# A change to a kernel

A Trainium2 kernel in raw Bass. Each change is traced through the code before it is run; then its result is given, and at the end why.

## The inputs

From the reference program:

~~~python
kernel_name = 'mk_flamingo_gated_d1_seqx_r2_9a2bf4'
~~~

The reference program's inputs, by name, type and shape:

~~~text
x: float32 [2, 2048, 512]
ctx_512: float32 [2, 128, 256]
g_xattn: float32 [1]
g_ffn: float32 [1]
L0_xattn_Wq: float32 [512, 512]
L0_xattn_bq: float32 [512]
L0_xattn_Wk: float32 [256, 512]
L0_xattn_bk: float32 [512]
L0_xattn_Wv: float32 [256, 512]
L0_xattn_bv: float32 [512]
L0_xattn_Wo: float32 [512, 512]
L0_xattn_bo: float32 [512]
L0_ffn_ln_gamma: float32 [512]
L0_ffn_ln_beta: float32 [512]
L0_ffn_router_w: float32 [8, 512]
L0_ffn_w12: float32 [8, 4096, 512]
L0_ffn_w3: float32 [8, 512, 2048]
~~~

## The kernel

This version passes the check below. Parts that the changes do not touch are left out, as marked.

~~~python
import concourse.bass as bass
from concourse import mybir
from contextlib import ExitStack
def flamingo_gated_layer(
    nc: bass.Bass,
    x: bass.AP,
    ctx_img: bass.AP,
    g_xattn: bass.AP,
    g_ffn: bass.AP,
    Wq: bass.AP,
    bq: bass.AP,
    Wk: bass.AP,
# ... lines 13 to 22 left out
):
# ... lines 24 to 28 left out
    P = 128
    B, S, D = x.shape
    LKV, DI = ctx_img.shape[1], ctx_img.shape[2]
    H = 16
    DK = D // H
    SCALE = float(DK) ** -0.5
    E, NCH, _, WCOLS = w_moe.shape
# ... lines 36 to 40 left out
    KD = D // P
    KI = DI // P
    HG = H // KD
    TB = 2 * P
    NB = T // TB
    NBB = NB // B
# ... lines 47 to 49 left out
    ROW = D + 8
# ... lines 51 to 54 left out
    with ExitStack() as whole:
        def sem(name):
            return whole.enter_context(nc.semaphore(name))
        stepped = {name: sem(f"stepped_{name}") for name in ("pool", "dve", "sp")}
# ... lines 59 to 61 left out
        ident = whole.enter_context(nc.sbuf_tensor("ident", [P, P], fp32))
        counts = whole.enter_context(nc.sbuf_tensor("counts", [1, E], i32))
        staged = whole.enter_context(nc.sbuf_tensor("staged", [P, 2 * H * LKV], fp32))
        early_hi, early_lo = (whole.enter_context(nc.sbuf_tensor(f"early_{h}", [P, KD, HG * LKV], f32r)) for h in ("hi", "lo"))
        later_hi, later_lo = (whole.enter_context(nc.sbuf_tensor(f"later_{h}", [P, H, P], f32r)) for h in ("hi", "lo"))
        bank = [whole.enter_context(nc.psum_tensor(f"bank{i}", [P, 512], fp32)) for i in range(8)]
# ... lines 68 to 72 left out
        raw_loaded = [sem(f"raw_loaded{i}") for i in range(2)]
        w_hi, w_lo = sem("w_hi"), sem("w_lo")
# ... lines 75 to 85 left out
        with ExitStack() as stage:
            def sb(name, shape, dt=fp32):
                return stage.enter_context(nc.sbuf_tensor(name, shape, dt))
# ... lines 89 to 94 left out
            gates = sb("gates", [P, 2])
            bqT = sb("bqT", [P, KD])
            bkT = sb("bkT", [P, KD])
            bv_row = sb("bv_row", [1, D])
            gamma_b = sb("gamma_b", [P, D])
            beta_b = sb("beta_b", [P, D])
            gbo_b = sb("gbo_b", [P, D])
            rwT = sb("rwT", [P, KD, E])
            wq_hi, wq_lo = (sb(f"wq_{h}", [P, KD, D], f32r) for h in ("hi", "lo"))
            wo_hi, wo_lo = (sb(f"wo_{h}", [P, KD, D], f32r) for h in ("hi", "lo"))
            k_hi, k_lo = ([t] + [sb(f"k_{h}{b}", [P, KD, HG * LKV], f32r) for b in range(1, B)]
# ... lines 106 to 110 left out
            probs = staged[:, :].rearrange("p (a h t) -> p a h t", a=2, h=H)
            pT = sb("pT", [P, H, TB])
            aT_hi, aT_lo = (sb(f"aT_{h}", [P, KD, TB], f32r) for h in ("hi", "lo"))
            xres = sb("xres", [P, 2, D])
            row = sb("row", [P, 2, ROW])
# ... lines 116 to 132 left out
            onehot = sb("onehot", [P, 2, TOPK, E])
            chosen = sb("chosen", [P, 2, E])
            before = sb("before", [P, 2, E])
            prod = sb("prod", [P, 2, TOPK, E])
            pos = sb("pos", [P, 2, TOPK])
# ... lines 138 to 149 stand in the diff
            shift1_mean, shift1_ready = sem("shift1_mean"), sem("shift1_ready")
            x_ready, x_hi, x_lo = sem("x_ready"), sem("x_hi"), sem("x_lo")
            q_ready, q_hi, q_lo = sem("q_ready"), sem("q_hi"), sem("q_lo")
            s_ready, max_ready, exp_done = sem("s_ready"), sem("max_ready"), sem("exp_done")
            rs_ready, pn_ready = sem("rs_ready"), sem("pn_ready")
            pt_ready, pt_first, pt_second = sem("pt_ready"), sem("pt_first"), sem("pt_second")
            v_ready, a_hi, a_lo = sem("v_ready"), sem("a_hi"), sem("a_lo")
            xb_ready, o_ready, x1_ready = sem("xb_ready"), sem("o_ready"), sem("x1_ready")
            stats2_ready, var2_ready, rstd2_ready, row_ready = (
                sem(n) for n in ("stats2_ready", "var2_ready", "rstd2_ready", "row_ready"))
            n_ready, xnT_ready = sem("n_ready"), sem("xnT_ready")
            l_ready, logits_ready, gap_ready, e1_ready = (
                sem(n) for n in ("l_ready", "logits_ready", "gap_ready", "e1_ready"))
            chosen_ready, c_ready, c_read, slot_ready, scattered = (
                sem(n) for n in ("chosen_ready", "c_ready", "c_read", "slot_ready", "scattered"))
            sums_ready, counts_ready = sem("sums_ready"), sem("counts_ready")
# ... lines 166 to 174 stand in the diff
            V_BANK = [bank[4], bank[4]]
            O_BANK = bank[6:8]
            N_BANK = [bank[6], bank[5]]
            L_BANK = C_BANK = bank[5]
            LAST = NB - 1
            is_last = lambda blk: isinstance(blk, int) and blk == LAST
            v_bank = lambda blk, i: (bank[4], bank[1])[i] if is_last(blk) else V_BANK[i]
            o_bank = lambda blk, a: bank[2 + a] if is_last(blk) else O_BANK[a]
            n_bank = lambda blk, a: bank[a] if is_last(blk) else N_BANK[a]
            l_bank = lambda blk: bank[4] if is_last(blk) else L_BANK
            res_of = lambda blk: xin if is_last(blk) else xres
# ... lines 186 to 191 stand in the diff
                with eng.Fori(3, NBB) as n:
                    step(n, 0, 0)
                step(NBB, 1, 0)
                with eng.Fori(NBB + 1, NB - 2) as n:
# ... lines 196 to 198 left out
            def has(n, ahead):
                return not isinstance(n, int) or 0 <= n + ahead < NB
            with nc.Block(no_gpsimd_drain=True) as block:
                @block.sync
                def _(sp):
                    def load_xin(blk):
                        sp.dma_start(xin[:, :, :], x_tok[bass.ds(blk * TB, TB), :].rearrange("(a p) d -> p a d", p=P))\
                          .then_inc(xin_loaded, 16)
                    def load_xres(blk):
# ... lines 208 to 237 stand in the diff
                    def fill(part, parts=(0, 10, 22, 34, FILLS)):
                        for i in range(parts[part], parts[part + 1]):
                            sp.dma_start(flat[:, i * 2 * ROW:(i + 1) * 2 * ROW], zeros[:, :]).then_inc(zero_filled, 16)
                    fill(0)
                    def step(n, b_s, b_v):
                        if has(n, 2):
                            sp.wait_ge(x_ready, 2 * (n + 1) + 2)
                            load_xin(n + 2)
                        if isinstance(n, int) and n < 3:
                            fill(n + 1)
                        if is_last(n):
                            sp.wait_ge(x_ready, 2 * NB)
                            load_xin(LAST)
                        if has(n, -2) and has(n, -1):
                            wait_apart(sp, "sp", x1_stored, 16 * (n - 1))
                            sp.wait_ge(row_ready, 2 * (n - 2) + 2)
                            load_xres(n - 1)
                        if has(n, -1):
                            sp.wait_ge(x1_ready, 2 * (n - 1) + 2)
                            sp.dma_start(out_tok[bass.ds((n - 1) * TB, TB), :].rearrange("(a p) d -> p a d", p=P),
                                         xres[:, :, :]).then_inc(x1_stored, 16)
                    steps(sp, step)
                    sp.wait_ge(pt_ready, 2 * KD * NB)
                    sp.dma_start(raw[0], w_moe[0:1, 0, :, :].rearrange("e p w -> (e p) w")).then_inc(raw_loaded[0], 16)
                    sp.wait_ge(x1_ready, 2 * NB)
                    sp.dma_start(out_tok[LAST * TB:NB * TB, :].rearrange("(a p) d -> p a d", p=P), xin[:, :, :])\
                      .then_inc(x1_stored, 16)
                    sp.wait_ge(x1_stored, 16 * NB)
                @block.gpsimd
                def _(pool):
                    nc.gpsimd.memset(zeros[:, :], 0.0).then_inc(consts_ready, 1)
# ... lines 269 to 272 left out
                    nc.gpsimd.memset(before[:, 0, :], 0.0).then_inc(cleared, 1)
                    pool.wait_ge(cleared, 1)
# ... lines 275 to 280 left out
                    nc.gpsimd.iota(tok_count[:, :], pattern=[[-P, 2]], base=T, channel_multiplier=-1,
                                   allow_small_or_imprecise_dtypes=True).then_inc(consts_ready, 1)
                    def rstd_x(blk):
                        wait_apart(pool, "pool", stats1_ready, blk + 1)
                        nc.gpsimd.tensor_scalar_add(var1[:, :], mv1[:, :, 1], EPS).then_inc(var1_ready, 1)
                        pool.wait_ge(var1_ready, blk + 1)
                        nc.gpsimd.tensor_tensor(rstd1[:, :], var1[:, :], neg_half[:, :], ALU.pow)\
                          .then_inc(rstd1_ready, 1)
                        pool.wait_ge(rstd1_ready, blk + 1)
# ... lines 290 to 299 stand in the diff
                        nc.gpsimd.tensor_tensor(probs[:, :, heads, :], probs[:, :, heads, :],
                                                rsums[:, :, heads].unsqueeze(3).to_broadcast([P, 2, HG, LKV]),
                                                ALU.mult).then_inc(pn_ready, 1)
                    def rstd_x1(blk):
                        wait_apart(pool, "pool", stats2_ready, blk + 1)
                        nc.gpsimd.tensor_scalar(var2[:, :], mv2[:, :, 1], 1.0 + EPS, EPS * EPS,
                                                ALU.mult, ALU.add).then_inc(var2_ready, 1)
                        pool.wait_ge(var2_ready, blk + 1)
                        nc.gpsimd.tensor_tensor(rstd2[:, :], var2[:, :], neg_half[:, :], ALU.pow)\
# ... lines 309 to 315 stand in the diff
                            pool.wait_ge(xres_loaded, 16 * blk + 16)
                        res = res_of(blk)
                        nc.gpsimd.tensor_tensor(res[:, :, :], res[:, :, :],
                                                gbo_b[:, :].unsqueeze(1).to_broadcast([P, 2, D]),
                                                ALU.add).then_inc(xb_ready, 1)
                    def scatter(blk):
                        wait_apart(pool, "pool", slot_ready, blk + 1)
                        if isinstance(blk, int) and blk == 0:
                            pool.wait_ge(zero_filled, 16 * (E * CAP // P // 2))
                        for a in range(2):
                            for k in range(TOPK):
                                nc.gpsimd.indirect_dma_start(
# ... lines 328 to 330 left out
                                    bounds_check=E * CAP - 1, oob_is_err=False).then_inc(scattered, 16)
                    pool.wait_ge(xn_ready, 2)
                    rstd_x(1)
                    def step(n, b_s, b_v):
# ... lines 335 to 340 left out
                            norm(n, 1)
                        if has(n, -1):
                            add_bias(n - 1)
                        if has(n, 2):
# ... lines 345 to 350 stand in the diff
                    norm(LAST, KD - 1)
                    rstd_x1(LAST - 1)
                    scatter(LAST - 2)
                    add_bias(LAST)
                    for a in range(2):
                        wait_apart(pool, "pool", stats2_ready, LAST + a + 1)
                        nc.gpsimd.tensor_scalar(var2[:, a:a + 1], mv2[:, a, 1:2], 1.0 + EPS, EPS * EPS,
                                                ALU.mult, ALU.add).then_inc(var2_ready, 1)
                        pool.wait_ge(var2_ready, LAST + a + 1)
                        nc.gpsimd.tensor_tensor(rstd2[:, a:a + 1], var2[:, a:a + 1], neg_half[:, a:a + 1], ALU.pow)                          .then_inc(rstd2_ready, 1)
                    scatter(LAST - 1)
                    scatter(LAST)
# ... lines 363 to 371 stand in the diff
                            nc.scalar.copy(xT_hi[:, 2 * i:2 * i + 2, :],
                                           X_BANK[i][:, :].rearrange("p (k t) -> p k t", k=2)).then_inc(x_hi, 1)
                    def q_halves(blk, i):
                        act.wait_ge(q_ready, 2 * blk + i + 1)
                        for m in (2 * i, 2 * i + 1):
                            nc.scalar.activation(qT_hi[:, m, :], Q_BANK[i][:, (m % 2) * TB:(m % 2 + 1) * TB],
                                                 ACT.Identity, bias=bqT[:, m:m + 1]).then_inc(q_hi, 1)
                    def exps(blk, idx):
                        g, t = divmod(idx, 2)
                        act.wait_ge(max_ready, 2 * KD * blk + idx + 1)
                        if not isinstance(blk, int) or blk > 0:
                            act.wait_ge(pt_ready, 2 * KD * (blk - 1) + idx + 1)
                        for hh in range(HG):
                            h = HG * g + hh
                            ins = nc.scalar.activation(probs[:, t, h, :], S_BANK[t][:, hh * LKV:(hh + 1) * LKV], ACT.Exp,
                                                       bias=neg_max[:, t, h:h + 1], accum_out=sums[:, t, h:h + 1])
                        ins.then_inc(exp_done, 1)
                    def pT_first(blk, g):
                        act.wait_ge(pt_ready, 2 * KD * blk + 2 * g + 1)
                        nc.scalar.copy(pT[:, HG * g:HG * (g + 1), 0:P],
                                       PT_BANK[0][:, :].rearrange("p (h t) -> p h t", h=HG)).then_inc(pt_first, 1)
# ... lines 393 to 396 left out
                    def norm_x(blk):
                        act.wait_ge(shift1_ready, blk + 1)
                        for a in range(2):
                            nc.scalar.activation(xin[:, a, :], xin[:, a, :], ACT.Identity, bias=shift1[:, a:a + 1],
                                                 scale=rstd1[:, a:a + 1]).then_inc(xn_ready, 1)
                    def rows_T(blk):
                        for a in range(2):
                            act.wait_ge(n_ready, 2 * blk + a + 1)
                            nc.scalar.copy(xnT[:, a, :, :], n_bank(blk, a)[:, :].rearrange("p (k t) -> p k t", k=KD))\
                              .then_inc(xnT_ready, 1)
                    def second_exp(blk):
                        act.wait_ge(gap_ready, blk + 1)
# ... lines 409 to 436 stand in the diff
                                    norm_x(n + 1)
                            if slot_no == 1 and has(n, -1):
                                a_halves(n - 1, 0)
                            if slot_no == 2:
# ... lines 441 to 470 left out
                    for i in range(NU):
                        nc.scalar.copy(unit(w12_hi, w3_hi, 0, i), raw_unit(0, i)).then_inc(w_hi, 1)
# ... lines 473 to 475 left out
                def _(dve):
# ... lines 477 to 486 left out
                    def stats_x(blk):
                        dve.wait_ge(xin_loaded, 16 * blk + 16)
                        for a in range(2):
                            nc.vector.bn_stats(bn1[:, a, :], xin[:, a, :]).then_inc(stats1_done, 1)
                        wait_apart(dve, "dve", stats1_done, 2 * blk + 2)
                        for a in range(2):
                            ins = nc.vector.bn_aggr(mv1[:, a, :], bn1[:, a, :])
                        ins.then_inc(stats1_ready, 1)
                    def x_rest(blk):
                        for i in range(2):
                            dve.wait_ge(x_hi, 2 * blk + i + 1)
                            nc.vector.tensor_tensor(xT_lo[:, 2 * i:2 * i + 2, :],
                                                    X_BANK[i][:, :].rearrange("p (k t) -> p k t", k=2),
                                                    xT_hi[:, 2 * i:2 * i + 2, :].bitcast(fp32), ALU.subtract)\
                              .then_inc(x_lo, 1)
                    def q_rest(blk, i):
                        dve.wait_ge(q_hi, KD * blk + 2 * i + 2)
                        for m in (2 * i, 2 * i + 1):
                            nc.vector.scalar_tensor_tensor(
# ... lines 506 to 550 stand in the diff
                        nc.vector.tensor_reduce(neg_max[:, t, HG * g:HG * (g + 1)],
                                                S_BANK[t][:, :].rearrange("p (h t) -> p h t", h=HG),
                                                AX.X, ALU.max, negate=True).then_inc(max_ready, 1)
                    def recips(blk, g):
                        heads = slice(HG * g, HG * (g + 1))
                        dve.wait_ge(exp_done, 2 * KD * blk + 2 * g + 2)
                        nc.vector.reciprocal(rsums[:, :, heads], sums[:, :, heads]).then_inc(rs_ready, 1)
                    def pT_second(blk, g):
                        dve.wait_ge(pt_ready, 2 * KD * blk + 2 * g + 2)
                        nc.vector.tensor_copy(pT[:, HG * g:HG * (g + 1), P:TB],
                                              PT_BANK[1][:, :].rearrange("p (h t) -> p h t", h=HG)).then_inc(pt_second, 1)
                    def a_rest(blk, i):
                        dve.wait_ge(a_hi, 2 * blk + i + 1)
                        nc.vector.tensor_tensor(aT_lo[:, 2 * i:2 * i + 2, :],
                                                v_bank(blk, i)[:, :].rearrange("p (k t) -> p k t", k=2),
                                                aT_hi[:, 2 * i:2 * i + 2, :].bitcast(fp32), ALU.subtract).then_inc(a_lo, 1)
                    def x1(blk, a):
# ... lines 568 to 570 left out
                        nc.vector.scalar_tensor_tensor(out=res[:, a, :], in0=o_bank(blk, a)[:, :],
                                                       scalar=gates[:, 0:1], in1=res[:, a, :],
                                                       op0=ALU.mult, op1=ALU.add).then_inc(x1_ready, 1)
                    def stats_x1(blk):
                        dve.wait_ge(x1_ready, 2 * blk + 2)
                        for a in range(2):
                            done(nc.vector.bn_stats(bn2[:, a, :], xres[:, a, :]))
                        settle(blk)
                        for a in range(2):
                            ins = nc.vector.bn_aggr(mv2[:, a, :], bn2[:, a, :])
# ... lines 581 to 586 stand in the diff
                        for a in range(2):
                            done(nc.vector.scalar_tensor_tensor(out=row[:, a, 0:D], in0=xres[:, a, :],
                                                                scalar=mv2[:, a, 0:1], in1=gamma_b[:, :],
                                                                op0=ALU.subtract, op1=ALU.mult))
                        settle(blk)
                        for a in range(2):
                            nc.vector.scalar_tensor_tensor(out=row[:, a, 0:D], in0=row[:, a, 0:D],
                                                           scalar=rstd2[:, a:a + 1], in1=beta_b[:, :],
                                                           op0=ALU.mult, op1=ALU.add).then_inc(row_ready, 1)
# ... lines 596 to 603 left out
                    def tail_rows(blk, tiles):
# ... lines 605 to 608 left out
                        else:
                            dve.wait_ge(zero_filled, 16 * (E * CAP // P // 2))
# ... lines 611 to 617 left out
                        for a in tiles:
                            nc.vector.scalar_tensor_tensor(out=to[:, a, 0:D], in0=to[:, a, 0:D],
                                                           scalar=rstd2[:, a:a + 1], in1=beta_b[:, :],
                                                           op0=ALU.mult, op1=ALU.add).then_inc(row_ready, 1)
# ... lines 622 to 645 left out
                    def place(blk):
                        dve.wait_ge(chosen_ready, blk + 1)
                        dve.wait_ge(c_ready, blk + 1)
                        nc.vector.tensor_tensor(
                            prod[:, :, :, :], onehot[:, :, :, :],
                            l_bank(blk)[:, 0:2 * E].rearrange("p (a e) -> p a e", a=2).unsqueeze(2).to_broadcast([P, 2, TOPK, E]),
                            ALU.mult).then_inc(c_read, 1)
# ... lines 653 to 750 left out
                    for i in range(NU):
                        dve.wait_ge(w_hi, i + 1)
                        nc.vector.tensor_tensor(unit(w12_lo, w3_lo, 0, i), raw_unit(0, i),
                                                unit(w12_hi, w3_hi, 0, i).bitcast(fp32), ALU.subtract).then_inc(w_lo, 1)
                @block.tensor
                def _(pe):
                    def passes(out_ap, pairs):
                        n, at = 3 * len(pairs), 0
                        for (s_hi, s_lo), (m_hi, m_lo) in pairs:
                            for st, mv in ((s_hi, m_hi), (s_hi, m_lo), (s_lo, m_hi)):
# ... lines 761 to 768 stand in the diff
                    for k in range(KD):
# ... lines 770 to 784 stand in the diff
                            for kk in range(2):
                                for a in range(2):
                                    last = nc.tensor.transpose(X_BANK[i][:, kk * TB + a * P:kk * TB + (a + 1) * P],
                                                               xin[:, a, (2 * i + kk) * P:(2 * i + kk + 1) * P], ident[:, :])
                            last.then_inc(x_ready, 1)
                    def queries(blk, i):
                        pe.wait_ge(x_lo, 2 * blk + 2)
                        for m in (2 * i, 2 * i + 1):
                            last = passes(Q_BANK[i][:, (m % 2) * TB:(m % 2 + 1) * TB],
                                          [((wq_hi[:, k, m * P:(m + 1) * P], wq_lo[:, k, m * P:(m + 1) * P]),
                                            (xT_hi[:, k, :], xT_lo[:, k, :])) for k in range(KD)])
                        last.then_inc(q_ready, 1)
                    def scores(n, idx, b):
# ... lines 798 to 801 left out
                        passes(S_BANK[t][:, :], [((qT_hi[:, g, t * P:(t + 1) * P], qT_lo[:, g, t * P:(t + 1) * P]),
                                                  (k_hi[b][:, g, :], k_lo[b][:, g, :]))]).then_inc(s_ready, 1)
                    def probs_T(blk, g):
                        pe.wait_ge(pn_ready, KD * blk + g + 1)
# ... lines 806 to 822 left out
                    def attention_out(blk, a):
                        pe.wait_ge(a_lo, 2 * blk + 2)
                        passes(o_bank(blk, a)[:, :],
                               [((aT_hi[:, k, a * P:(a + 1) * P], aT_lo[:, k, a * P:(a + 1) * P]),
                                 (wo_hi[:, k, :], wo_lo[:, k, :])) for k in range(KD)]).then_inc(o_ready, 1)
# ... lines 828 to 834 left out
                    def router(blk):
                        pe.wait_ge(xnT_ready, 2 * blk + 2)
                        for a in range(2):
                            for k in range(KD):
                                last = nc.tensor.matmul(l_bank(blk)[:, a * E:(a + 1) * E], xnT[:, a, k, :], rwT[:, k, :],
                                                        start=(k == 0), stop=(k == KD - 1))
                        last.then_inc(l_ready, 1)
                    def positions(blk):
                        pe.wait_ge(chosen_ready, blk + 1)
                        both = l_bank(blk)[:, 0:2 * E]
                        nc.tensor.matmul(both, upper[:, :], chosen[:, :, :].rearrange("p a e -> p (a e)"),
# ... lines 846 to 861 stand in the diff
                            if slot_no == 0 and has(n, -1):
                                probs_T(n - 1, 2)
                                heads(n - 1, 0, b_v)
                            if slot_no == 1 and has(n, 0):
                                if has(n, -3):
                                    pe.wait_ge(c_read, n - 2)
                                queries(n, 1)
# ... lines 869 to 875 left out
                            if slot_no == 3:
                                if has(n, -1):
                                    pe.wait_ge(a_lo, 2 * (n - 1) + 1)
# ... lines 879 to 885 stand in the diff
                                    if has(n, 1):
                                        pe.wait_ge(x_lo, 2 * (n + 1) + 1)
                                    else:
# ... lines 889 to 891 left out
                            if slot_no == 5:
                                if has(n, -2):
                                    router(n - 2)
                                if has(n, 1):
                                    queries(n + 1, 0)
                            if slot_no == 6:
                                if has(n, 0):
# ... lines 899 to 905 stand in the diff
                                    positions(n - 2)
                                if has(n, -1):
                                    if has(n, 1):
# ... lines 909 to 928 left out
                    nc.tensor.matmul(bank[0][:, 0:E], ones[:, :], chosen[:, 0, :], start=True, stop=True).then_inc(counts_ready, 1)
        with ExitStack() as stage:
            def sb(name, shape, dt=fp32):
                return stage.enter_context(nc.sbuf_tensor(name, shape, dt))
# ... lines 933 to 958 left out
            xrow_loaded = [sem(f"xrow_loaded{i}") for i in range(NXL)]
            xa_tp, xa_hi, xa_lo = sem("xa_tp"), sem("xa_hi"), sem("xa_lo")
            xb_tp, xb_hi, xb_lo = sem("xb_tp"), sem("xb_hi"), sem("xb_lo")
            g_ready, u_ready = sem("g_ready"), sem("u_ready")
            silu_ready, h32_ready = sem("silu_ready"), sem("h32_ready")
            hhi_ready, hlo_ready = sem("hhi_ready"), sem("hlo_ready")
            y_ready, y_added, y_cleared = sem("y_ready"), sem("y_added"), sem("y_cleared")
            yout_ready, yout_free = sem("yout_ready"), sem("yout_free")
            weights_ready, added, idx_done = sem("weights_ready"), sem("added"), sem("idx_done")
# ... lines 968 to 1062 left out
            with nc.Block(no_gpsimd_drain=True) as block:
                @block.sync
                def _(sp):
# ... lines 1066 to 1071 left out
                    with sp.Fori(0, E - 1) as e:
                        for c in range(NCH):
                            sp.wait_ge(w_lo, units_before(e, c + 1))
                            load_weights(e + (c + 2) // NCH, (c + 2) % NCH, c % 2)
                            if c == 1:
                                wait_apart(sp, "sp", weights_ready, e + 1)
                                sp.wait_ge(xb_lo, XB * e + XB)
                                for s in range(NXL):
                                    load_slots(sp, e + 1, s)
                    for c in range(NCH - 1):
                        sp.wait_ge(w_lo, units_before(E - 1, c + 1))
                        load_weights(E - 1 if c + 2 < NCH else 0, (c + 2) % NCH, c % 2)
                        if c == 1:
                            wait_apart(sp, "sp", weights_ready, E)
                            sp.wait_ge(xb_lo, XB * E)
# ... lines 1087 to 1089 left out
                def _(pool):
# ... lines 1091 to 1093 left out
                    with pool.Fori(0, E) as e:
# ... lines 1095 to 1103 left out
                        nc.gpsimd.tensor_tensor(wdiff[:, :], wdiff[:, :], first_is_e[:, :], ALU.mult).then_inc(idx_done, 1)
                        pool.wait_ge(idx_done, 3 * e + 3)
                        nc.gpsimd.tensor_tensor(wslot[:, :], wdiff[:, :], xrow[:, :, C_W1], ALU.add).then_inc(weights_ready, 1)
                        nc.gpsimd.tensor_scalar_add(e_now[:, :], e_now[:, :], 1.0).then_inc(idx_done, 1)
                        wait_apart(pool, "pool", idx_done, 3 * e + 4)
                        def scatters(nt):
                            for t in reversed(range(NT)):
# ... lines 1111 to 1113 left out
                                nc.gpsimd.indirect_dma_start(
                                    out=out_tok, out_offset=bass.IndirectOffsetOnAxis(ap=token[:, i:i + 1], axis=0),
                                    in_=yout[:, i, :] if t < nt else nothing[:, :], in_offset=None,
                                    bounds_check=T - 1, oob_is_err=False, compute_op=ALU.add).then_inc(added, 16)
# ... lines 1118 to 1121 left out
                def _(act):
                    def w_high(par, i):
                        nc.scalar.copy(unit(w12_hi, w3_hi, par, i), raw_unit(par, i)).then_inc(w_hi, 1)
# ... lines 1125 to 1131 left out
                    def chunk(nt, e, c, par, half, first, last):
# ... lines 1133 to 1141 left out
                        def scaled(t):
                            act.wait_ge(y_added, downs_done(nt, tiles, t))
                            nc.scalar.activation(yout[:, t, :], yacc[:, t, :], ACT.Copy,
                                                 scale=wslot[:, t:t + 1]).then_inc(yout_ready, tile_of(nt, t))
# ... lines 1146 to 1183 left out
                def _(dve):
# ... lines 1185 to 1188 left out
                    def x_low(i, high, at, done):
                        dve.wait_ge(high, at)
                        cols = slice(i * P, (i + 1) * P)
# ... lines 1192 to 1196 left out
                    def chunk(nt, e, c, par, half, first, last):
# ... lines 1198 to 1202 left out
                        def add(t, at, opens, y=None):
# ... lines 1204 to 1263 left out
                def _(pe):
# ... lines 1265 to 1282 left out
                    def chunk(nt, e, c, par, half, first, last):
# ... lines 1284 to 1292 left out
                        def g1(b):
                            W = BLOCKS[nt][b] * P
                            cols = slice(first_tile(nt, b) * P, first_tile(nt, b + 1) * P)
# ... lines 1296 to 1323 left out
                        def g2(t, b, earlier, y=None):
# ... lines 1325 to 1333 left out
                            cols = slice((t - first_tile(nt, b)) * P, (t - first_tile(nt, b) + 1) * P)
# ... lines 1335 to 1403 left out
~~~

## The check

Each version is built for the chip and then run in the instruction-level simulator with its race detector on. The run must end, and the outputs must be finite and agree with the reference within bounds. A version can fail by a data race, a semaphore race, a deadlock, NaN or inf, wrong values, a read of memory that it has not written, or a refusal by the build. The simulator fills memory that was never written with NaN and refuses most reads of bytes that still belong to an earlier tile.

## Change 1, to the kernel above

~~~diff
--- before.py
+++ after.py
@@ -138,12 +138,17 @@
             over = sb("over", [P, 2, TOPK])
             slotf = sb("slotf", [P, 2, TOPK])
             slot, last_slot = (sb(f"{n}slot", [P, 2, TOPK], i32) for n in ("", "last_"))
-            kv_loaded, wq_loaded, wo_loaded, late_loaded = (
-                sem(n) for n in ("kv_loaded", "wq_loaded", "wo_loaded", "late_loaded"))
-            consts_ready, prep_pe, prep_act, prep_dve, prep_pool = (
-                sem(n) for n in ("consts_ready", "prep_pe", "prep_act", "prep_dve", "prep_pool"))
+            ctx_loaded, wk_loaded, wq_loaded, wv_loaded, gates_loaded, wo_loaded, late_loaded = (
+                sem(n) for n in ("ctx_loaded", "wk_loaded", "wq_loaded", "wv_loaded", "gates_loaded", "wo_loaded", "late_loaded"))
+            turned, k_made, v_made = sem("turned"), sem("k_made"), sem("v_made")
+            k_biased, k_rounded = sem("k_biased"), sem("k_rounded")
+            wq_rounded, wo_rounded, gates_ready = sem("wq_rounded"), sem("wo_rounded"), sem("gates_ready")
+            turned_read, wq_split, k0_split, vals_ready, late_ready = (
+                sem(n) for n in ("turned_read", "wq_split", "k0_split", "vals_ready", "late_ready"))
+            k1_rounded, k1_split = sem("k1_rounded"), sem("k1_split")
+            consts_ready, k0_cleared = sem("consts_ready"), sem("k0_cleared")
             zero_filled = sem("zero_filled")
-            cleared, prep_split = sem("cleared"), sem("prep_split")
+            cleared = sem("cleared")
             xin_loaded, xres_loaded, x1_stored = sem("xin_loaded"), sem("xres_loaded"), sem("x1_stored")
             stats1_done, stats1_ready, var1_ready, rstd1_ready, xn_ready = (
                 sem(n) for n in ("stats1_done", "stats1_ready", "var1_ready", "rstd1_ready", "xn_ready"))
@@ -166,9 +171,12 @@
             rows_done, tail_done = sem("rows_done"), sem("tail_done")
             whole_rows = lambda ap, k: ap.rearrange("p (k a) n -> p k (a n)", k=k)
             DH = D // LKV
-            N_KV = 10
-            wq_raw, wo_raw = (whole_rows(probs[:, i, :, :], KD) for i in range(2))
-            wk_raw, wv_raw = (whole_rows(probs[:, 1, i * KI * DH:(i + 1) * KI * DH, :], KI) for i in range(2))
+            wq_raw = whole_rows(probs[:, 0, :, :], KD)
+            early = pT[:, :, :].rearrange("p h t -> p (h t)")
+            wk_raw, wv_raw = (early[:, i * KI * D:(i + 1) * KI * D].rearrange("p (k n) -> p k n", k=KI) for i in range(2))
+            wo_raw = early[:, 2 * KI * D:2 * KI * D + KD * D].rearrange("p (k n) -> p k n", k=KD)
+            assert 2 * KI * D + KD * D == H * TB
+            bias_rows = xres
             S_BANK, PT_BANK = bank[0:2], bank[2:4]
             X_BANK = bank[6:8]
             Q_BANK = [bank[7], bank[5]]
@@ -186,6 +194,8 @@
             slot_of = lambda blk: last_slot if is_last(blk) else slot
             spare_row = zeros[:, :].rearrange("p (a r) -> p a r", a=2)
             row_of = lambda blk: spare_row if isinstance(blk, int) and blk == LAST - 1 else row
+            keys = lambda b, rows: row[rows, b, 0:KD * LKV].rearrange("p (m t) -> p m t", m=KD)
+            diagonal = [(slice(DK * hh, DK * (hh + 1)), slice(LKV * hh, LKV * (hh + 1))) for hh in range(HG)]
             def steps(eng, step):
                 for n in range(3):
                     step(n, 0, 0)
@@ -208,30 +218,26 @@
                         sp.dma_start(xres[:, :, :], x_tok[bass.ds(blk * TB, TB), :].rearrange("(a p) d -> p a d", p=P))\
                           .then_inc(xres_loaded, 16)
                     wide = lambda w: w.rearrange("(k p) n -> p k n", p=P)
-                    kv_parts = [
-                        (row[:, :, 0:DI], ctx_img.rearrange("b s d -> s b d")),
-                        (row[0:E, 0, DI:DI + D // 2], router_w[:, 0:D // 2]),
-                        (row[0:E, 1, DI:DI + D // 2], router_w[:, D // 2:D]),
-                        (wk_raw, wide(Wk)),
-                        (bkT[:, :], bk.rearrange("(m p) -> p m", p=P)),
-                        (bqT[:, :], bq.rearrange("(m p) -> p m", p=P)),
-                        (bv_row[:, :], bv.rearrange("(a n) -> a n", a=1)),
-                        (gates[:, 0:1], g_xattn.partition_broadcast(P)),
-                        (gates[:, 1:2], g_ffn.partition_broadcast(P)),
-                        (wv_raw, wide(Wv)),
-                    ]
-                    assert len(kv_parts) == N_KV
-                    for dst, src in kv_parts:
-                        sp.dma_start(dst, src, allow_slow_non_contiguous=True).then_inc(kv_loaded, 16)
                     load_xin(0)
+                    for dst, src in ((row[:, :, 0:DI], ctx_img.rearrange("b s d -> s b d")),
+                                     (row[0:E, 0, DI:DI + D // 2], router_w[:, 0:D // 2]),
+                                     (row[0:E, 1, DI:DI + D // 2], router_w[:, D // 2:D]),
+                                     (bias_rows[0:KD, 0, 0:P], bk.rearrange("(m p) -> m p", p=P)),
+                                     (bias_rows[0:KD, 1, 0:P], bq.rearrange("(m p) -> m p", p=P))):
+                        sp.dma_start(dst, src).then_inc(ctx_loaded, 16)
+                    sp.dma_start(wk_raw, wide(Wk)).then_inc(wk_loaded, 16)
                     sp.dma_start(wq_raw, wide(Wq)).then_inc(wq_loaded, 16)
-                    load_xres(0)
+                    sp.dma_start(wv_raw, wide(Wv)).then_inc(wv_loaded, 16)
+                    sp.dma_start(bv_row[:, :], bv.rearrange("(a n) -> a n", a=1)).then_inc(wv_loaded, 16)
+                    sp.dma_start(wo_raw, wide(Wo)).then_inc(wo_loaded, 16)
+                    for i, g in enumerate((g_xattn, g_ffn)):
+                        sp.dma_start(gates[:, i:i + 1], g.partition_broadcast(P), allow_slow_non_contiguous=True)\
+                          .then_inc(gates_loaded, 16)
+                    sp.wait_ge(x_ready, 2)
+                    load_xin(1)
                     for dst, src in ((gbo_b, bo), (gamma_b, ln_gamma), (beta_b, ln_beta)):
                         sp.dma_start(dst[:, :], src.partition_broadcast(P)).then_inc(late_loaded, 16)
-                    sp.wait_ge(x_ready, 2)
-                    load_xin(1)
-                    sp.wait_ge(prep_pe, 3)
-                    sp.dma_start(wo_raw, wide(Wo)).then_inc(wo_loaded, 16)
+                    load_xres(0)
                     sp.wait_ge(consts_ready, 1)
                     flat = xbuf.rearrange("(p r) n -> p (r n)", p=P)
                     FILLS = E * CAP // P // 2
@@ -290,10 +296,22 @@
                         nc.gpsimd.tensor_tensor(shift1[:, :], mv1[:, :, 0], rstd1[:, :], ALU.mult).then_inc(shift1_mean, 1)
                         wait_apart(pool, "pool", shift1_mean, blk + 1)
                         nc.gpsimd.tensor_scalar(shift1[:, :], shift1[:, :], -1.0, None, ALU.mult).then_inc(shift1_ready, 1)
-                    for t in k_hi + k_lo:
+                    for t in (k_hi[0], k_lo[0]):
                         last = nc.gpsimd.memset(t[:, :, :].bitcast(fp32), 0.0)
-                    last.then_inc(prep_pool, 1)
+                    last.then_inc(k0_cleared, 1)
                     rstd_x(0)
+                    for t in k_hi[1:] + k_lo[1:]:
+                        last = nc.gpsimd.memset(t[:, :, :].bitcast(fp32), 0.0)
+                    last.then_inc(cleared, 1)
+                    def later_keys():
+                        pool.wait_ge(cleared, 2)
+                        pool.wait_ge(k_biased, B * KD)
+                        for rows, cols in diagonal:
+                            nc.gpsimd.tensor_copy(k_hi[1][rows, :, cols], keys(1, rows)).then_inc(k1_rounded, 1)
+                        pool.wait_ge(k1_rounded, HG)
+                        for rows, cols in diagonal:
+                            nc.gpsimd.tensor_tensor(k_lo[1][rows, :, cols], keys(1, rows),
+                                                    k_hi[1][rows, :, cols].bitcast(fp32), ALU.subtract).then_inc(k1_split, 1)
                     def norm(blk, g):
                         heads = slice(HG * g, HG * (g + 1))
                         pool.wait_ge(rs_ready, KD * blk + g + 1)
@@ -309,7 +327,7 @@
                           .then_inc(rstd2_ready, 1)
                     def add_bias(blk):
                         if isinstance(blk, int) and blk == 0:
-                            pool.wait_ge(prep_dve, 5)
+                            pool.wait_ge(late_ready, 1)
                         if is_last(blk):
                             pool.wait_ge(xin_loaded, 16 * NB + 16)
                         else:
@@ -345,6 +363,8 @@
                             rstd_x(n + 2)
                         if has(n, 0):
                             norm(n, 2)
+                        if isinstance(n, int) and n == 0:
+                            later_keys()
                         if has(n, -2) and not is_last(n):
                             scatter(n - 2)
                     steps(pool, step)
@@ -363,9 +383,6 @@
                     pool.wait_ge(scattered, 64 * NB)
                 @block.scalar
                 def _(act):
-                    act.wait_ge(kv_loaded, 16 * N_KV)
-                    nc.scalar.activation(gates[:, :], gates[:, :], ACT.Tanh).then_inc(prep_act, 1)
-                    nc.scalar.mul(bkT[:, :], bkT[:, :], SCALE).then_inc(prep_act, 1)
                     def x_halves(blk):
                         for i in range(2):
                             act.wait_ge(x_ready, 2 * blk + i + 1)
@@ -409,28 +426,30 @@
                         nc.scalar.activation(e1[:, :, :], gap[:, :, :], ACT.Exp).then_inc(e1_ready, 1)
                     norm_x(0)
                     act.wait_ge(wq_loaded, 16)
-                    nc.scalar.copy(wq_hi[:, :, :], wq_raw).then_inc(prep_act, 1)
+                    for k in range(KD):
+                        nc.scalar.copy(wq_hi[:, k, :], wq_raw[:, k, :]).then_inc(wq_rounded, 1)
                     x_halves(0)
-                    act.wait_ge(prep_act, 2)
-                    act.wait_ge(prep_pe, 2)
-                    for b in range(B):
-                        for m in range(KD):
-                            nc.scalar.activation(row[:, b, m * LKV:(m + 1) * LKV], bank[4 + b][:, m * LKV:(m + 1) * LKV],
-                                                 ACT.Identity, bias=bkT[:, m:m + 1], scale=SCALE).then_inc(prep_act, 1)
+                    act.wait_ge(k0_cleared, 1)
+                    act.wait_ge(k_biased, KD)
+                    for rows, cols in diagonal:
+                        nc.scalar.copy(k_hi[0][rows, :, cols], keys(0, rows)).then_inc(k_rounded, 1)
+                    act.wait_ge(wo_loaded, 16)
+                    nc.scalar.copy(wo_hi[:, :, :], wo_raw).then_inc(wo_rounded, 1)
+                    act.wait_ge(gates_loaded, 32)
+                    nc.scalar.activation(gates[:, :], gates[:, :], ACT.Tanh).then_inc(gates_ready, 1)
                     q_halves(0, 0)
-                    act.wait_ge(prep_dve, 2)
+                    act.wait_ge(wq_split, 1)
                     def step(n, b_s, b_v):
                         for slot_no in range(2 * KD):
                             if slot_no == 0 and has(n, -1):
                                 exps(n - 1, 2 * KD - 1)
+                            if slot_no > 0 and has(n, 0):
+                                exps(n, slot_no - 1)
                             if isinstance(n, int) and n == 0 and slot_no == 2:
                                 norm_x(1)
-                                act.wait_ge(wo_loaded, 16)
-                                nc.scalar.copy(wo_hi[:, :, :], wo_raw).then_inc(prep_act, 1)
-                                act.wait_ge(prep_dve, 5)
-                            if slot_no > 0 and has(n, 0):
-                                exps(n, slot_no - 1)
                             if slot_no == 0:
+                                if isinstance(n, int) and n == 1:
+                                    act.wait_ge(late_ready, 1)
                                 if has(n, -1):
                                     pT_first(n - 1, 2)
                                 if has(n, 1) and not (isinstance(n, int) and n == 0):
@@ -506,45 +525,48 @@
                                 out=qT_lo[:, m, :], in0=Q_BANK[i][:, (m % 2) * TB:(m % 2 + 1) * TB],
                                 scalar=bqT[:, m:m + 1], in1=qT_hi[:, m, :].bitcast(fp32),
                                 op0=ALU.add, op1=ALU.subtract).then_inc(q_lo, 1)
-                    dve.wait_ge(prep_pe, 1)
+                    stats_x(0)
                     dve.wait_ge(consts_ready, 2)
+                    dve.wait_ge(turned, 1)
                     ctxT = xnT
                     for b in range(B):
                         nc.vector.tensor_copy(ctxT[:, b, 0:KI, :], bank[b][:, 0:KI * P].rearrange("p (k t) -> p k t", k=KI))
-                    nc.vector.tensor_copy(rwT[:, :, :], bank[2][:, 0:KD * E].rearrange("p (k e) -> p k e", k=KD))\
-                      .then_inc(prep_dve, 1)
-                    stats_x(0)
-                    dve.wait_ge(prep_act, 3)
-                    nc.vector.tensor_tensor(wq_lo[:, :, :], wq_raw, wq_hi[:, :, :].bitcast(fp32), ALU.subtract)\
-                      .then_inc(prep_dve, 1)
+                    nc.vector.tensor_copy(rwT[:, :, :], bank[2][:, 0:KD * E].rearrange("p (k e) -> p k e", k=KD))
+                    nc.vector.tensor_scalar(bkT[:, :], bank[2][:, KD * E:KD * E + KD], SCALE, None, ALU.mult)
+                    nc.vector.tensor_copy(bqT[:, :], bank[2][:, KD * E + KD:KD * E + 2 * KD]).then_inc(turned_read, 1)
+                    def keys_biased(b):
+                        dve.wait_ge(turned_read, 1)
+                        dve.wait_ge(k_made, b + 1)
+                        for m in range(KD):
+                            nc.vector.tensor_scalar(row[:, b, m * LKV:(m + 1) * LKV], bank[4 + b][:, m * LKV:(m + 1) * LKV],
+                                                    SCALE, bkT[:, m:m + 1], ALU.mult, ALU.add).then_inc(k_biased, 1)
+                    keys_biased(0)
+                    for k in range(KD):
+                        dve.wait_ge(wq_rounded, k + 1)
+                        last = nc.vector.tensor_tensor(wq_lo[:, k, :], wq_raw[:, k, :], wq_hi[:, k, :].bitcast(fp32),
+                                                       ALU.subtract)
+                    last.then_inc(wq_split, 1)
                     x_rest(0)
-                    dve.wait_ge(prep_pool, 1)
-                    dve.wait_ge(prep_act, 3 + B * KD)
-                    keys = lambda b, rows: row[rows, b, 0:KD * LKV].rearrange("p (m t) -> p m t", m=KD)
-                    diagonal = [(slice(DK * hh, DK * (hh + 1)), slice(LKV * hh, LKV * (hh + 1))) for hh in range(HG)]
-                    for b in range(B):
-                        for rows, cols in diagonal:
-                            last = nc.vector.tensor_copy(k_hi[b][rows, :, cols], keys(b, rows))
-                    last.then_inc(prep_split, 1)
-                    dve.wait_ge(prep_split, 1)
-                    for b in range(B):
-                        for rows, cols in diagonal:
-                            last = nc.vector.tensor_tensor(k_lo[b][rows, :, cols], keys(b, rows),
-                                                           k_hi[b][rows, :, cols].bitcast(fp32), ALU.subtract)
-                    last.then_inc(prep_dve, 1)
+                    keys_biased(1)
+                    for i, (rows, cols) in enumerate(diagonal):
+                        dve.wait_ge(k_rounded, i + 1)
+                        last = nc.vector.tensor_tensor(k_lo[0][rows, :, cols], keys(0, rows),
+                                                       k_hi[0][rows, :, cols].bitcast(fp32), ALU.subtract)
+                    last.then_inc(k0_split, 1)
                     q_rest(0, 0)
                     def late_splits():
                         stats_x(1)
-                        dve.wait_ge(prep_pe, 3)
+                        dve.wait_ge(v_made, 1)
                         for b in range(B):
                             last = nc.vector.tensor_copy(vals[b][:, :, :], bank[2 + b][:, :].rearrange("p (h d) -> p h d", h=H))
-                        last.then_inc(prep_dve, 1)
-                        dve.wait_ge(prep_act, 4 + B * KD)
+                        last.then_inc(vals_ready, 1)
+                        dve.wait_ge(wo_rounded, 1)
                         nc.vector.tensor_tensor(wo_lo[:, :, :], wo_raw, wo_hi[:, :, :].bitcast(fp32), ALU.subtract)
+                        dve.wait_ge(gates_ready, 1)
                         dve.wait_ge(late_loaded, 48)
                         for a in range(2):
                             nc.vector.memset(row[:, a, D:ROW], 0.0)
-                        nc.vector.tensor_scalar(gbo_b[:, :], gbo_b[:, :], gates[:, 0:1], None, ALU.mult).then_inc(prep_dve, 1)
+                        nc.vector.tensor_scalar(gbo_b[:, :], gbo_b[:, :], gates[:, 0:1], None, ALU.mult).then_inc(late_ready, 1)
                     def maxima(n, idx):
                         g, t = divmod(idx, 2)
                         dve.wait_ge(s_ready, 2 * KD * n + idx + 1)
@@ -581,6 +603,8 @@
                         ins.then_inc(stats2_ready, 1)
                     def rows(blk):
                         dve.wait_ge(rstd2_ready, blk + 1)
+                        if isinstance(blk, int) and blk == 0:
+                            dve.wait_ge(k1_split, HG)
                         if not isinstance(blk, int) or blk > 0:
                             dve.wait_ge(scattered, 64 * blk)
                         dve.wait_ge(stats2_ready, blk + 1)
@@ -761,8 +785,8 @@
                                 last = nc.tensor.matmul(out_ap, st, mv, start=(at == 0), stop=(at == n - 1))
                                 at += 1
                         return last
-                    pe.wait_ge(kv_loaded, 16 * N_KV)
                     pe.wait_ge(consts_ready, 2)
+                    pe.wait_ge(ctx_loaded, 16 * 5)
                     for b in range(B):
                         for k in range(KI):
                             nc.tensor.transpose(bank[b][:, k * P:(k + 1) * P], row[:, b, k * P:(k + 1) * P], ident[:, :])
@@ -770,15 +794,17 @@
                         a, c = divmod(k, KD // 2)
                         last = nc.tensor.transpose(bank[2][:, k * E:(k + 1) * E],
                                                    row[0:E, a, DI + c * P:DI + (c + 1) * P], ident[0:E, 0:E])
-                    last.then_inc(prep_pe, 1)
-                    pe.wait_ge(prep_dve, 1)
+                    for i in range(2):
+                        last = nc.tensor.transpose(bank[2][:, KD * E + i * KD:KD * E + (i + 1) * KD],
+                                                   bias_rows[0:KD, i, 0:P], ident[0:KD, 0:KD])
+                    last.then_inc(turned, 1)
                     ctxT = xnT
-                    for b in range(B):
+                    def keys_made(b):
                         for m in range(KD):
                             for k in range(KI):
                                 last = nc.tensor.matmul(bank[4 + b][:, m * LKV:(m + 1) * LKV], wk_raw[:, k, m * P:(m + 1) * P],
                                                         ctxT[:, b, k, :], start=(k == 0), stop=(k == KI - 1))
-                    last.then_inc(prep_pe, 1)
+                        last.then_inc(k_made, 1)
                     def transposes_x(blk):
                         pe.wait_ge(xn_ready, 2 * blk + 2)
                         for i in range(2):
@@ -846,16 +872,23 @@
                                          start=True, stop=False)
                         nc.tensor.matmul(both, ones[:, :], before[:, :, :].rearrange("p a e -> p (a e)"),
                                          start=False, stop=True).then_inc(c_ready, 1)
+                    pe.wait_ge(turned_read, 1)
+                    pe.wait_ge(wk_loaded, 16)
+                    keys_made(0)
                     transposes_x(0)
+                    keys_made(1)
+                    pe.wait_ge(wq_split, 1)
+                    queries(0, 0)
+                    pe.wait_ge(wv_loaded, 32)
                     for b in range(B):
                         for k in range(KI):
                             nc.tensor.matmul(bank[2 + b][:, :], ctxT[:, b, k, :], wv_raw[:, k, :], start=(k == 0), stop=False)
                         last = nc.tensor.matmul(bank[2 + b][:, :], ones[0:1, :], bv_row[:, :], start=False, stop=True)
-                    last.then_inc(prep_pe, 1)
-                    pe.wait_ge(prep_dve, 2)
-                    queries(0, 0)
-                    pe.wait_ge(prep_dve, 3)
+                    last.then_inc(v_made, 1)
+                    pe.wait_ge(k0_split, 1)
                     def step(n, b_s, b_v):
+                        if isinstance(n, int) and n == NBB:
+                            pe.wait_ge(k1_split, HG)
                         for slot_no in range(2 * KD):
                             if has(n, 0):
                                 scores(n, slot_no, b_s)
@@ -879,7 +912,7 @@
                                     heads(n - 1, 1, b_v)
                             if slot_no == 4:
                                 if isinstance(n, int) and n == 0:
-                                    pe.wait_ge(prep_dve, 4)
+                                    pe.wait_ge(vals_ready, 1)
                                 if has(n, 0):
                                     probs_T(n, 0)
                                 if has(n, -2):
@@ -899,7 +932,7 @@
                                     probs_T(n, 1)
                                 if has(n, -1):
                                     if isinstance(n, int) and n == 1:
-                                        pe.wait_ge(prep_dve, 5)
+                                        pe.wait_ge(late_ready, 1)
                                     attention_out(n - 1, 0)
                             if slot_no == 7:
                                 if has(n, -2):
~~~

### Trace

1. Hunks in order.
- Semaphores: `kv_loaded` and `prep_*` are split into single-purpose ones.
- Layouts: `wk_raw`, `wv_raw` and `wo_raw` move from `probs` into `pT`. The new name `bias_rows = xres` appears.
- `keys` and `diagonal` move up, unchanged.
- SP: loads are reordered. `bk` and `bq` go into `bias_rows[0:KD, 0/1, 0:P]`. The wait `prep_pe >= 3` is removed. `load_xres(0)` comes after `x_ready >= 2`.
- Pool: the batch-0 memsets signal `k0_cleared`, the batch-1 memsets signal `cleared`, and `later_keys` is new.
- `add_bias(0)` waits on `late_ready`.
- Pool step 0 calls `later_keys`.
- ACT: the early tanh and the `bkT` scaling are removed.
- ACT: `wq_hi` is copied per k, ACT writes `k_hi[0]`, and the `wo_hi` copy and tanh come earlier.
- DVE: `bkT` and `bqT` are read from `bank[2]`. `keys_biased` writes `row` from `bank[4+b]`.
- `rows(0)` waits on `k1_split`.
- PE: two bias transposes into `bank[2]`, and `keys_made` per batch into `bank[4+b]`.
- PE: the prologue is reordered, with `queries(0,0)` ahead of the V matmuls (`bank[2+b]`), and `k1_split` is awaited at `n == NBB`.
- Two PE waits are renamed to `vals_ready` and `late_ready`.

2. Sizes. `o_bank(blk, a)[:, :]` is a whole bank of 512 columns, so D = 512, KD = 4, DK = 32, HG = 4. `S_BANK` holds HG·LKV = 512, so LKV = 128. B = 2, from `row[:, :, 0:DI]`. The assert reads 2·KI·512 + 2048 = 16·256 = 4096, which gives KI = 2. The old layout agrees: two slices of KI·DH = 8 heads fill the 16 heads of `probs[:, 1]`. The assert holds.

3. Can `load_xres(0)` overwrite `bias_rows` before PE reads it? SP waits `x_ready >= 2` first. `x_ready` is incremented by the last transposes of `transposes_x(0)`, issued after the bias transposes and after `pe.wait_ge(turned_read, 1)`. DVE raises `turned_read` after waiting `turned >= 1`, which rides on the last bias transpose. The chain `turned`, `turned_read`, `x_ready` closes this. It also orders the bias DMA, through `ctx_loaded >= 80`, before the xres DMA.

4. DMA counts. `ctx_loaded` has 5 DMAs and the wait is 80. `wv_loaded` has 2 and the wait is 32. `gates_loaded` has 2 and the wait is 32. `late_loaded` has 3 and the wait is 48. Every wait is the full total, so partial completions cannot meet it.

5. Bias path. `bias_rows[0:4, i, 0:128]` transposes to `[128, 4]` at columns 4E+4i of `bank[2]`, with `ident[0:4, 0:4]`, fp32 throughout. Row m, column p holds `bk[m·128+p]`, which lands at `[p, m]` as before. DVE forms `bkT = SCALE·bk`, then `psum·SCALE + bkT`, the same value as the old activation. The pointer scalar `bkT` is read on DVE only after `dve.wait_ge(turned_read, 1)`, which rides on the instruction after the `bkT` write. ACT reads `bqT` in `q_halves(0,0)` after `k_biased >= 4`, which follows that same wait.

6. `row` reuse. `keys_biased(0)` overwrites `row[:, 0, 0:512]`, which held the context and `router_w`. PE read those before `turned`, and DVE waited on `turned`. `keys_biased(1)` writes `row[:, 1]` while ACT reads `row[:, 0]`, which is disjoint. `k_biased` has one incrementer, DVE: 1..4 for batch 0 and 5..8 for batch 1. ACT waits 4 and Pool waits 8. `rows(0)` rewrites `row` after `k1_split >= 4`, so Pool's reads of batch 1 are over. The tail rows come later on DVE.

7. `pT` now holds raw weights. Who writes `pT` first, and are all raw readers done by then? The readers are PE (`wk_raw`, `wv_raw`), ACT (`wo_raw`, copy) and DVE (`wo_raw`, subtract).
- `pT_first(0,0)` and `pT_second(0,0)` write heads 0..3, flat 0..1023, which is `wk_raw`. They wait on `pt_ready` from `probs_T(0,0)`, after `vals_ready`, after `v_made`. `v_made` rides on a matmul later than every `wk_raw` and `wv_raw` read, and the Trainium skill, "TensorE: Matmul & The Clock Gate", says matmuls complete in program order.
- `wo_raw` is flat 2048..4095, heads 8..15, so g = 2 and 3. `pT_first(0,2)` runs at step 1, slot 0, directly after `act.wait_ge(late_ready, 1)`. `late_ready` rides on the last instruction of `late_splits`, after the `wo_lo` subtract.
- The calls of `pT_second(0,2)` and `late_splits` are left out. `pT_second(0,2)` needs `pt_ready >= 6` from step 1, while PE waits on `vals_ready` in step 0, so `late_splits` is issued earlier on DVE. ACT's `wo_hi` copy precedes it through `wo_rounded`.

8. `wq_raw` in `probs[:, 0]`: `exps(0,0)` writes it after `act.wait_ge(wq_split, 1)`, carried by the last of the four subtracts. `probs[:, 1]` no longer holds weights, so dropping the old slot-2 wait ahead of the `exps` loses nothing.

9. PSUM banks in the prologue.
- `bank[4]`: written by `keys_made(0)`, read after `k_made >= 1`. Its next writer is `heads` in step 1, far behind `k0_split`.
- `bank[5]`: written by `keys_made(1)`, read by `keys_biased(1)` after `k_made >= 2`. The next writer is `queries(0,1)` at slot 1. PE has passed `k0_split`, which DVE raises after `keys_biased(1)` in its queue.
- `bank[7]`: `queries(0,0)` waits `x_lo >= 2`, which covers DVE's read and, through `x_hi`, ACT's.
- `bank[2]`, `bank[3]`: the V matmuls follow `turned_read`. `probs_T(0,0)` follows `vals_ready`.
- `bank[0]`, `bank[1]`: `scores` follow `turned_read`.

10. Key tiles. ACT writes `k_hi[0]` after `k0_cleared`, which rides on the second memset. DVE writes `k_lo[0]` diagonal i after `k_rounded >= i+1`, inheriting that wait. PE reads both after `k0_split`. Partition starts are 0, 32, 64, 96, and both SBUF inputs share `rows`. For batch 1, `cleared` reaches 1 at the `before` memset and 2 at the new memsets, both from Pool. The Trainium skill, "GPSIMD Engine Reference", warns that consecutive Pool instructions are no barrier. Here `cleared >= 2` precedes the copies and `k1_rounded >= 4` precedes the subtracts. All Pool operands are in SBUF. PE waits `k1_split >= 4` at `step(NBB, 1, 0)`, an int, the first use of batch 1. Whether the build accepts an f32r output from a Pool `tensor_copy` or `tensor_tensor`, the Trainium skill does not say. This stays open.

11. Deadlock, run in order. Pool: memsets, then `rstd_x(0)` after DVE `stats_x(0)`, which is now first. ACT runs `norm_x(0)` and the wq copies. PE: transposes, `turned`. DVE: `turned_read`. PE: `keys_made(0)`, `transposes_x(0)`, `keys_made(1)`. DVE: `keys_biased(0)`, `wq_split`, `x_rest(0)` after ACT `x_halves(0)`, `keys_biased(1)`, then `k_rounded`. ACT needs only `k_biased >= 4` and `k0_cleared` for that. ACT's `wo_loaded` and `gates_loaded` DMAs are issued before any SP wait. `q_halves(0,0)` follows `queries(0,0)`. `norm_x(1)` now follows `exps(0,1)`, and its dependencies `stats_x(1)` and `rstd_x(1)` precede Pool's steps. `later_keys` needs `k_biased >= 8`, reached in the prologue. No cycle appears in the printed lines.

12. `gates`: the `gbo_b` scaling follows `gates_ready`. `x1` is later on DVE, and `add_bias(0)` waits on `late_ready` and `xres_loaded`. No SBUF tensor is added, only about ten semaphores net.

13. Weighing. No certain fault was found. The riskiest new access is the reuse of `pT` over `wo_raw`, closed by `act.wait_ge(late_ready, 1)` at `n == 1`. Next is `xres` over `bias_rows`, closed by `sp.wait_ge(x_ready, 2)`. The remaining risks are the f32r writes from Pool and same-engine orderings in lines left out. The forecast is a pass.

Verdict before the run: it passes the check (chance of passing: 66 in 100).

### Result

The version failed with a data race.

~~~text
RaceCondition: Serialization hazard (Pool instruction with Q7 core 2 reading SBUF partitions 32-47 then Pool instruction with Q7 core 0 reading SBUF partitions 32-47): the earlier instruction is Pool instruction #34 and engine Pool is only synchronized with Pool instructions through #32 when the current instruction issues; two Q7 cores both reading, or both writing, the same 16 SBUF partitions at the same time can corrupt data and hang the Pool engine (seen on trn2 hardware). Make the Pool engine wait for the earlier instruction's completion before it issues the current one.
Earlier instruction:
I-308 :  PL TensorTensor wait:S[rs_ready]>=3 out=[dt.float32@staged_set+1024:[[4096, 128], [2048, 2], [1, 512]]] in=[dt.float32@staged_set+1024:[[4096, 128], [2048, 2], [1, 512]], dt.float32@rsums_set+8:[[32, 128], [16, 2], [1, 4], [0, 128]]] op=AluOpType.mult  update:S[pn_ready]++1
Current instruction:
I-312 :  PL TensorCopy out=[dt.float32r@k_hi1_set+65664:[[2048, 32], [512, 4], [1, 128]]] in=[dt.float32@row_set+33800:[[1040, 32], [1, 512]]]  update:S[k1_rounded]++1
~~~

## Trying a fix

The message pairs two reads of partitions 32-47. The earlier, I-308, waits rs_ready>=3: it is norm(0, 2), starting at partition 0, so core 2 serves 32-47. The current, I-312, is the second k_hi[1] copy in later_keys: row_set+33800 is 32*1040+520, and a start at partition 32 gives 32-47 to core 0. The change's later_keys() call follows norm(0, 2), and its waits, cleared, 2 and k_biased, B * KD, cover nothing of that norm. A repair can await pn_ready 3, which norm(0, 2) signals, before the copies. The same slip stands at the exit: nothing after the offset subtracts awaits them, and the next full-partition Pool instruction, likely norm(0, 3), again uses core 2 on 32-47. Waiting k1_split, HG inside later_keys covers whatever follows.

~~~diff
--- before.py
+++ after.py
@@ -306,4 +306,5 @@
                     def later_keys():
                         pool.wait_ge(cleared, 2)
+                        pool.wait_ge(pn_ready, 3)
                         pool.wait_ge(k_biased, B * KD)
                         for rows, cols in diagonal:
@@ -313,4 +314,5 @@
                             nc.gpsimd.tensor_tensor(k_lo[1][rows, :, cols], keys(1, rows),
                                                     k_hi[1][rows, :, cols].bitcast(fp32), ALU.subtract).then_inc(k1_split, 1)
+                        pool.wait_ge(k1_split, HG)
                     def norm(blk, g):
                         heads = slice(HG * g, HG * (g + 1))
~~~

Both borders between full-partition and offset Pool instructions are now closed. Inside later_keys the four copies use disjoint partitions, and k1_rounded separates them from the subtracts, which use the same cores. pn_ready stands at 3 once norm(0, 2) completes, and k1_split reaches 4 from Pool alone, so neither wait can deadlock. The remaining risk is a second fault in the reordered prologue or in left-out lines, hidden because the run stopped here. A pass is likely. Chance of passing: 82 in 100.

The patched version passed the check.

The pass confirms that `pool.wait_ge(pn_ready, 3)` removes the reported pair; the patched version was not run on a chip. It cures the fault with a real ordering and gives up the overlap at both borders of `later_keys`. The exit wait was not tested alone, and `norm(0, 3)` rests on left-out lines. "nothing after the offset subtracts awaits them" is too wide: PE and DVE wait on `k1_split`; Pool did not.

## Why change 1 failed

The deciding rule comes from the message: two Q7 cores may not both read, or both write, the same 16 SBUF partitions at once, whatever the tensors. The cores are counted from the start partition of the operand, so a slice that does not start at 0 meets a full-partition instruction on different cores. Before the change the copies and subtracts ran on DVE, so `norm` had no such neighbour on Pool. The message reports corruption and hangs on trn2.

The trace in hindsight. Step 10 went wrong. It cited the warning that consecutive Pool instructions are no barrier, then closed with "`cleared >= 2` precedes the copies and `k1_rounded >= 4` precedes the subtracts". That tests only producers of the same tensors. It never looked at the instruction ahead of `later_keys()`.

The diff prints `norm(n, 2)` immediately before the call, and the step itself listed starts "0, 32, 64, 96", so 32-partition Pool instructions next to a 128-partition one were visible. What was missing was the question of which core serves each partition in the two instructions.

The f32r doubt in steps 10 and 13 was no fault: the build accepted those outputs, and the patched version keeps them. Step 13 placed the remaining same-engine risk "in lines left out", while the unordered pair stood in printed lines. Step 12's "about ten semaphores net" is miscounted: 20 added, 6 removed, 14 net. Step 1 says that the tanh comes earlier. Only the `wo_hi` copy does; the tanh moves later, from the head of ACT's program to after that copy.

To carry over. When work on a partition slice moves onto GpSimd, count the Q7 cores from each operand's start partition and compare with the Pool instructions before and after it. Where two instructions would have different cores both read, or both write, the same 16 partitions, Pool must have waited for the earlier one's completion before it issues the later one, even where they share no tensor.
